# A change to a kernel

A Trainium2 kernel in Tile for eight cores. Each change is traced through the code before it is run; then its result is given, and at the end why.

## The reference

~~~python
import numpy as np
import jax
import jax.numpy as jnp
def _softmax(x, axis=-1):
    return jax.nn.softmax(x, axis=axis)
def _gelu(x):
    return jax.nn.gelu(x, approximate=True)
def _silu(x):
    return jax.nn.silu(x)
def _sigmoid(x):
    return jax.nn.sigmoid(x)
def _layernorm(x, axis=-1, eps=1e-05):
    m = jnp.mean(x, axis=axis, keepdims=True)
    v = jnp.var(x, axis=axis, keepdims=True)
    return (x - m) / jnp.sqrt(v + eps)
def _scatter_add(tgt, idx, src, axis=0):
    return tgt.at[idx].add(src)
def _segment_sum(src, seg, n):
    return jax.ops.segment_sum(src, seg, n)
kernel_name = 'mk_seq_preln_d1_jaxref_r8_38cda3'
def setup_float32(seed: int=0):
    np.random.seed(seed)
    _w = jnp.asarray
    def _L0_attn_setup():
        import jax, jax.numpy as jnp
        import numpy as np
        HEADS, D_MODEL, D_V = (16, 128, 64)
        D_K = D_MODEL // HEADS
        key = jax.random.key(0)
        k1, k2, k3, k4, k5 = jax.random.split(key, 5)
        B, T = (2, 256)
        s = 1.0 / np.sqrt(D_MODEL)
        return {'x': jax.random.normal(k1, (B, T, D_MODEL), dtype=jnp.float32), 'Wq': jax.random.normal(k2, (D_MODEL, HEADS * D_K), dtype=jnp.float32) * s, 'Wk': jax.random.normal(k3, (D_MODEL, HEADS * D_K), dtype=jnp.float32) * s, 'Wv': jax.random.normal(k4, (D_MODEL, HEADS * D_V), dtype=jnp.float32) * s, 'Wo': jax.random.normal(k5, (HEADS * D_V, D_MODEL), dtype=jnp.float32) * (1.0 / np.sqrt(HEADS * D_V))}
    _L0_attn_in = _L0_attn_setup()
    def _L0_ffn_setup():
        import jax, jax.numpy as jnp
        import numpy as np
        NUM_EXPERTS = 8
        EXPERT_CAPACITY = 2.0
        key = jax.random.key(0)
        k1, k2, k3, k4 = jax.random.split(key, 4)
        B, T, C, H, E = (4, 512, 128, 512, NUM_EXPERTS)
        x = jax.random.normal(k1, (B, T, C), jnp.float32)
        gate_w = jax.random.normal(k2, (C, E), jnp.float32) * 0.02
        w1 = jax.random.normal(k3, (E, C, H), jnp.float32) * 0.02
        w2 = jax.random.normal(k4, (E, H, C), jnp.float32) * 0.02
        return {'x': x, 'gate_w': gate_w, 'w1': w1, 'w2': w2}
    _L0_ffn_in = _L0_ffn_setup()
    _d = {'L0_attn_x': _L0_attn_in['x'], 'L0_attn_Wq': _L0_attn_in['Wq'], 'L0_attn_Wk': _L0_attn_in['Wk'], 'L0_attn_Wv': _L0_attn_in['Wv'], 'L0_attn_Wo': _L0_attn_in['Wo'], 'L0_ffn_gate_w': _L0_ffn_in['gate_w'], 'L0_ffn_w1': _L0_ffn_in['w1'], 'L0_ffn_w2': _L0_ffn_in['w2']}
    _x0 = _d['L0_attn_x']
    _d['L0_attn_x'] = jax.random.normal(jax.random.fold_in(jax.random.key(0), 1), (16, 256, 128), dtype=_x0.dtype)
    del _x0
    return _d
def reference_float32(L0_attn_x, L0_attn_Wq, L0_attn_Wk, L0_attn_Wv, L0_attn_Wo, L0_ffn_gate_w, L0_ffn_w1, L0_ffn_w2):
    def _L0_attn_ref(x, Wq, Wk, Wv, Wo):
        import jax, jax.numpy as jnp
        import numpy as np
        HEADS, D_MODEL, D_V = (16, 128, 64)
        D_K = D_MODEL // HEADS
        B, T, _ = x.shape
        scale = jnp.asarray(np.sqrt(D_K), x.dtype)
        q = (x @ Wq).reshape(B, T, HEADS, D_K).transpose(0, 2, 1, 3)
        k = (x @ Wk).reshape(B, T, HEADS, D_K).transpose(0, 2, 1, 3)
        v = (x @ Wv).reshape(B, T, HEADS, D_V).transpose(0, 2, 1, 3)
        scores = jnp.einsum('bhqd,bhkd->bhqk', q, k) / scale
        causal = jnp.triu(jnp.ones((T, T), dtype=bool), k=1)
        scores = jnp.where(causal, jnp.asarray(-jnp.inf, scores.dtype), scores)
        attn = jax.nn.softmax(scores, axis=-1)
        ctx = jnp.einsum('bhqk,bhkd->bhqd', attn, v)
        out = ctx.transpose(0, 2, 1, 3).reshape(B, T, HEADS * D_V)
        return out @ Wo
    def _L0_ffn_ref(x, gate_w, w1, w2):
        import jax, jax.numpy as jnp
        import numpy as np
        NUM_EXPERTS = 8
        EXPERT_CAPACITY = 2.0
        B, T, C = x.shape
        E = gate_w.shape[1]
        cap = int(EXPERT_CAPACITY * T / E)
        scores = jnp.einsum('BTC,CE->BTE', x, gate_w)
        probs = jax.nn.softmax(scores, axis=-1)
        probs_et = jnp.transpose(probs, (0, 2, 1))
        top_p, top_idx = jax.lax.top_k(probs_et, cap)
        xin = jnp.take_along_axis(x[:, None, :, :], top_idx[..., None], axis=2)
        h = jax.nn.gelu(jnp.einsum('BElC,ECH->BElH', xin, w1), approximate=False)
        y = jnp.einsum('BElH,EHC->BElC', h, w2)
        y = y * top_p[..., None]
        b_idx = jnp.arange(B)[:, None, None]
        out = jnp.zeros((B, T, C), x.dtype).at[b_idx, top_idx].add(y)
        return out
    x = L0_attn_x
    x = x + _L0_attn_ref(_layernorm(x, axis=-1), L0_attn_Wq, L0_attn_Wk, L0_attn_Wv, L0_attn_Wo)
    x = x + _L0_ffn_ref(_layernorm(x, axis=-1), L0_ffn_gate_w, L0_ffn_w1, L0_ffn_w2)
    return x
_drawn_inputs = setup_float32
def setup_float32(seed=0):
    import zlib
    import numpy as np
    out = dict(_drawn_inputs(seed))
    spreads = {}
    factors = {'L0_ffn_gate_w': 5.358, 'L0_ffn_w1': 4.79, 'L0_ffn_w2': 4.711}
    for name, (base, spread) in spreads.items():
        noise = np.random.default_rng([zlib.crc32(name.encode()), seed]).standard_normal(out[name].shape)
        drawn = base * np.exp(spread * noise) if base else spread * noise
        out[name] = jnp.asarray(drawn.astype(out[name].dtype))
    for name, factor in factors.items():
        out[name] = (out[name] * factor).astype(out[name].dtype)
    return out
def setup_inputs():
    return {k: jnp.asarray(v).astype(jnp.bfloat16) for k, v in setup_float32(0).items()}
def reference(**inputs):
    out = reference_float32(**{k: v.astype(jnp.float32) for k, v in inputs.items()})
    return jax.tree.map(lambda v: v.astype(jnp.bfloat16), out)
~~~

## The kernel

This version passes the check below.

~~~python
import numpy as np
import ml_dtypes
import concourse.bass as bass
from concourse import mybir
F32 = mybir.dt.float32
BF = mybir.dt.bfloat16
I32 = mybir.dt.int32
ALU = mybir.AluOpType
ACT = mybir.ActivationFunctionType
AX = mybir.AxisListType
PSUM = bass.MemoryType.PSUM
D = 128
H = 16
DV = 64
E = 8
HID = 512
CAP = 64
ACT_E = (2, 3, 6, 7)
def input_shard_spec():
    return {"L0_attn_x": (("core_a", "core_b", "hbm"), None, None)}
def _consts(nc):
    i = np.arange(128)
    ident = np.eye(128, dtype=np.float32)
    slot = np.arange(CAP)
    iota = np.concatenate([slot, 2 * slot - 255])
    iota = np.broadcast_to(iota, (128, 2 * CAP)).astype(np.float32)
    mean = np.full((128, 128), 1.0 / 128, np.float32)
    sel = np.zeros((128, E, 128), np.float32)
    for r in range(24):
        sel[r, r % 8, :] = 1.0
    cb = np.concatenate([ident, mean, iota, sel.reshape(128, -1)], axis=1).astype(ml_dtypes.bfloat16)
    qm = np.stack([((i // 8) % 4 == j) for j in range(4)], axis=1).astype(np.float32)
    eps = np.full((128, 1), 1e-5, np.float32)
    tie = np.stack([255 - i, 127 - i], axis=1).astype(np.int32)
    tie = np.repeat(tie[:, :, None], E, axis=2).reshape(128, 16).view(np.float32)
    cf = np.concatenate([qm, eps, tie, ident], axis=1).astype(np.float32)
    return nc.inline_tensor(np.ascontiguousarray(cb), name="cb"), nc.inline_tensor(np.ascontiguousarray(cf), name="cf")
def kernel(tc, ins, outs):
    nc = tc.nc
    x = ins["L0_attn_x"]
    out = outs[0]
    cb_d, cf_d = _consts(nc)
    V, A, G, T, S_ = nc.vector, nc.scalar, nc.gpsimd, nc.tensor, nc.sync
    with (
        tc.tile_pool(name="w", bufs=1) as wp,
        tc.tile_pool(name="pt", bufs=6) as ptp,
        tc.tile_pool(name="s", bufs=2) as sp,
        tc.tile_pool(name="ct", bufs=5) as ctp,
        tc.tile_pool(name="htp", bufs=5) as htp,
        tc.tile_pool(name="cx", bufs=2, space=PSUM) as pcx,
        tc.tile_pool(name="yy", bufs=1, space=PSUM) as py,
        tc.tile_pool(name="ms", bufs=1, space=PSUM) as pms,
    ):
        sc_cm = tc.tile_pool(name="sc", bufs=2, space=PSUM, reuse_waits="tile")
        psc = sc_cm.__enter__()
        def bank(pool, shape, dt, name):
            t = pool.tile([128, 2048 // (2 if dt == BF else 4)], dt, name=name)
            n = int(np.prod(shape[1:]))
            v = t[0 : shape[0], 0:n]
            if len(shape) == 3:
                v = v.rearrange("p (a b) -> p a b", b=shape[2])
            elif len(shape) == 4:
                v = v.rearrange("p (a b c) -> p a b c", b=shape[2], c=shape[3])
            return v
        A.preload_act_table_set("natural_log_exp_and_others")
        x_sb = wp.tile([128, 4, D], BF, name="x_sb")
        cb = wp.tile([128, 384 + E * 128], BF, name="cb")
        cf = wp.tile([128, 149], F32, name="cf")
        wq = wp.tile([128, 128], BF, name="wq")
        wk = wp.tile([128, 128], BF, name="wk")
        wv = wp.tile([128, H * DV], BF, name="wv")
        wo = wp.tile([128, 4, 2, D], BF, name="wo")
        gw = wp.tile([128, E], BF, name="gw")
        w1 = wp.tile([128, E, HID], BF, name="w1")
        w2 = wp.tile([128, E, 4, D], BF, name="w2")
        xr = x.rearrange("b (k p) c -> p (b k) c", p=128)
        S_.dma_start(out=x_sb[:, 0:2, :], in_=xr[:, 0:2, :])
        A.dma_start(out=cf[:, 0:21], in_=cf_d[:, 0:21])
        G.dma_start(out=cb[:, 0:128], in_=cb_d[:, 0:128])
        S_.dma_start(out=wq[:], in_=ins["L0_attn_Wq"][:, :])
        S_.dma_start(out=wk[:], in_=ins["L0_attn_Wk"][:, :])
        S_.dma_start(out=x_sb[:, 2:4, :], in_=xr[:, 2:4, :])
        S_.dma_start(out=wv[:], in_=ins["L0_attn_Wv"][:, :])
        wod = ins["L0_attn_Wo"].rearrange("(pr f j d) c -> f d j pr c", pr=2, f=2, j=4, d=64)
        for f in range(2):
            for pr in range(2):
                S_.dma_start(out=wo[64 * f : 64 * f + 64, :, pr, :], in_=wod[f, :, :, pr, :])
        S_.dma_start(out=gw[:], in_=ins["L0_ffn_gate_w"][:, :])
        S_.dma_start(out=cf[:, 21:149], in_=cf_d[:, 21:149])
        S_.dma_start(out=cb[:, 128:], in_=cb_d[:, 128:])
        S_.dma_start(out=w1[:], in_=ins["L0_ffn_w1"].rearrange("e c h -> c e h"))
        S_.dma_start(out=w2[:], in_=ins["L0_ffn_w2"].rearrange("e (k p) c -> p e k c", p=128))
        ident = cb[:, 0:128]
        mean = cb[:, 128:256]
        iota = cb[:, 256:384].rearrange("p (u s) -> p u s", u=2)
        sel = cb[0:24, 384:].rearrange("p (e m) -> p e m", m=128)
        qmask = cf[:, 0:4]
        eps = cf[:, 4:5]
        tie = cf[:, 5:21].rearrange("p (a e) -> p a e", e=E)
        identf = cf[:, 21:149]
        def stats(src, tag):
            st = sp.tile([128, 2, 6], F32, name="st" + tag)
            mv = sp.tile([128, 2, 2], F32, name="mv" + tag)
            lv = sp.tile([128, 2], F32, name="lv" + tag)
            rs = sp.tile([128, 2], F32, name="rs" + tag)
            for i in range(2):
                V.bn_stats(out=st[:, i, :], in_=src(i))
            for i in range(2):
                V.bn_aggr(out=mv[:, i, :], in_=st[:, i, :])
            A.activation(lv[:], mv[:, :, 1], ACT.Ln, bias=eps)
            A.activation(rs[:], lv[:], ACT.Exp, scale=-0.5)
            return mv, rs
        def apply(dst, src, mv, rs):
            for i in range(2):
                V.tensor_scalar(
                    out=dst[:, i, :], in0=src(i), scalar1=mv[:, i, 0:1], scalar2=rs[:, i : i + 1],
                    op0=ALU.subtract, op1=ALU.mult,
                )
        zz = wp.tile([128, 512], BF, name="zz")
        V.memset(zz[:], 0.0)
        dum = wp.tile([128, 1], F32, name="dum")
        kq = wp.tile([128, 2, 2, 256], BF, name="kq")
        qm = wp.tile([128, 4, 512], BF, name="qm")
        v = wp.tile([128, 4, H, DV + 1], BF, name="v")
        x2 = wp.tile([128, 4, D], F32, name="x2")
        G.memset(v[:, :, :, DV : DV + 1], 1.0)
        xnT = [None, None]
        def warm(n):
            dm = psc.tile([128, 2, 512], F32, name="sc")[:, 0, :]
            for _ in range(n):
                T.matmul(dm, lhsT=zz[:, 0:128], rhs=zz[:], start=True, stop=True)
        xnb = [None, None]
        lnst = [None, None]
        def ln_stats(b):
            lnst[b] = stats(lambda i: x_sb[:, 2 * b + i, :], "1")
        def ln_apply(b):
            xnb[b] = sp.tile([128, 2, D], BF, name="xn")
            apply(xnb[b], lambda i: x_sb[:, 2 * b + i, :], *lnst[b])
        def ln_transpose(b, pool, name):
            tp = bank(pool, [128, 2, 128], BF, name)
            for i in range(2):
                T.transpose(tp[:, i, :], xnb[b][:, i, :], ident)
            xnT[b] = sp.tile([128, 2, 128], BF, name="xt")
            V.tensor_copy(xnT[b][:], tp)
        def qk_mm(b, which, pool, name):
            p = bank(pool, [128, 256], F32, name)
            T.matmul(p, lhsT=(wq if which == "q" else wk)[:], rhs=xnT[b][:].rearrange("p a b -> p (a b)"), start=True, stop=True)
            return p
        def q_mask(b, j, src):
            ts = slice(256 * b, 256 * b + 256)
            V.tensor_scalar(out=qm[:, j, ts], in0=src, scalar1=qmask[:, j : j + 1], scalar2=None, op0=ALU.mult)
        def v_mm(i, hh, pool, name):
            vps = bank(pool, [128, 8, 64], F32, name)
            T.matmul(vps.rearrange("p h d -> p (h d)"), lhsT=xnT[i // 2][:, i % 2, :], rhs=wv[:, hh * 512 : (hh + 1) * 512], start=True, stop=True)
            return vps
        def v_ev(i, hh, vps, eng):
            dst = v[:, i, 8 * hh : 8 * hh + 8, 0:DV]
            if eng is A:
                A.copy(dst, vps)
            else:
                V.tensor_copy(dst, vps)
        def scores(b, j, half):
            sc = psc.tile([128, 2, 512], F32, name="sc")
            t0 = b * 256
            for u in range(2):
                g = half * 2 + u
                rows = slice(32 * g, 32 * g + 32)
                T.matmul(sc[:, u, 128:384], lhsT=kq[rows, b, 0, 0:128], rhs=qm[rows, j, t0 : t0 + 256], start=True, stop=True)
                T.matmul(sc[:, u, 0:128], lhsT=kq[rows, b, 0, 128:256], rhs=qm[rows, j, t0 + 128 : t0 + 256], start=True, stop=True)
            return sc
        def probs(sc):
            pt = ptp.tile([128, 2, 384], BF, name="pt")
            A.activation(pt[:], sc[:, :, 0:384], ACT.Exp, scale=8.0 ** -0.5)
            dg = pt[:, :, 0:256].rearrange("p a (k q) -> p a k q", q=128)
            G.affine_select(
                out=dg, in_=dg, pattern=[[0, 2], [0, 2], [1, 128]], compare_op=ALU.is_ge, fill=0.0, base=0, channel_multiplier=-1,
            )
            return pt
        def ctx_mm(b, j, pts, pool=None, nm="cx"):
            cxs = []
            for q in range(2):
                cx = bank(pool or pcx, [128, 4, DV + 1], F32, nm)
                for g in range(4):
                    h = 4 * g + j
                    pt, u = pts[g // 2], g % 2
                    if q == 0:
                        T.matmul(cx[:, g, :], lhsT=pt[:, u, 128:256], rhs=v[:, 2 * b, h, :], start=True, stop=True)
                    else:
                        T.matmul(cx[:, g, :], lhsT=pt[:, u, 256:384], rhs=v[:, 2 * b, h, :], start=True, stop=False)
                        T.matmul(cx[:, g, :], lhsT=pt[:, u, 0:128], rhs=v[:, 2 * b + 1, h, :], start=False, stop=True)
                cxs.append(cx)
            return cxs
        def norm(cxs):
            cn = sp.tile([128, 2, 4, DV], BF, name="cn")
            rd = sp.tile([128, 2, 4], F32, name="rd")
            for q in range(2):
                V.reciprocal(rd[:, q], cxs[q][:, :, DV])
            for q in range(2):
                V.tensor_tensor(out=cn[:, q], in0=cxs[q][:, :, 0:DV], in1=rd[:, q].unsqueeze(2).to_broadcast([128, 4, DV]), op=ALU.mult)
            return cn
        def ctx_tr(cn):
            tp = bank(pms, [128, 2, 2, 128], BF, "ms")
            for q in range(2):
                for pr in range(2):
                    T.transpose(tp[:, q, pr, :], cn[:, q, 2 * pr : 2 * pr + 2, :].rearrange("p a d -> p (a d)"), ident)
            return tp
        def ct_ev(tp):
            ct = ctp.tile([128, 2, 2, 128], BF, name="ct")
            V.tensor_copy(ct[:], tp)
            return ct
        def wo_mm(y, j, ct):
            for q in range(2):
                for pr in range(2):
                    T.matmul(
                        y[:, q, :], lhsT=ct[:, q, pr, :], rhs=wo[:, j, pr, :],
                        start=(j == 0 and pr == 0 and q == 0), stop=(j == 3 and pr == 1), skip_group_check=True,
                    )
        def chain(b, st, pool, pname):
            x2b = lambda i: x2[:, 2 * b + i, :]
            sb = lambda shape, dt, name: sp.tile(shape, dt, name=name)
            xn2 = sb([128, 2, D], BF, "xn2")
            bst, mv, lv, rs = sb([128, 2, 6], F32, "st2"), sb([128, 2, 2], F32, "mv2"), sb([128, 2], F32, "lv2"), sb([128, 2], F32, "rs2")
            tp = bank(pool, [128, 2, 128], F32, pname)
            for i in range(2):
                T.transpose(tp[:, i, :], x2b(i), identf)
            x2T = sb([128, 2, 128], F32, "x2T")
            yield
            for i in range(2):
                V.bn_stats(out=bst[:, i, :], in_=x2b(i))
            A.copy(x2T[:], tp)
            yield
            for i in range(2):
                V.bn_aggr(out=mv[:, i, :], in_=bst[:, i, :])
            gp = bank(pool, [128, 2, E], F32, pname)
            for i in range(2):
                T.matmul(gp[:, i, :], lhsT=x2T[:, i, :], rhs=gwc[:], start=True, stop=True)
            A.activation(lv[:], mv[:, :, 1], ACT.Ln, bias=eps)
            A.activation(rs[:], lv[:], ACT.Exp, scale=-0.5)
            yield
            mx = sb([128, 2], F32, "mx")
            V.tensor_reduce(out=mx[:], in_=gp, axis=AX.X, op=ALU.max)
            yield
            ex = sb([128, 2, E], F32, "ex")
            V.tensor_tensor(out=ex[:], in0=gp, in1=mx[:].unsqueeze(2).to_broadcast([128, 2, E]), op=ALU.subtract)
            sm = sb([128, 2], F32, "sm")
            for i in range(2):
                A.activation(ex[:, i, :], ex[:, i, :], ACT.Exp, scale=rs[:, i : i + 1], accum_out=sm[:, i : i + 1])
            st["last"] = sm
            yield
            rsm = sb([128, 2], F32, "rsm")
            V.reciprocal(rsm[:], sm[:])
            yield
            p = sb([128, 2, E], F32, "p")
            V.scalar_tensor_tensor(
                out=p[:], in0=ex[:], scalar=1e-30, in1=rsm[:].unsqueeze(2).to_broadcast([128, 2, E]), op0=ALU.max, op1=ALU.mult
            )
            yield
            key = sb([128, 2, E], F32, "key")
            V.scalar_tensor_tensor(
                out=key[:].bitcast(I32), in0=p[:].bitcast(I32), scalar=-256, in1=tie.bitcast(I32), op0=ALU.bitwise_and, op1=ALU.bitwise_or
            )
            yield
            k3 = sb([128, 2, 3, E], BF, "k3")
            r1 = sb([128, 2, E], F32, "r1")
            V.tensor_copy(k3[:, :, 0, :], key[:])
            yield
            V.tensor_tensor(out=r1[:], in0=key[:], in1=k3[:, :, 0, :], op=ALU.subtract)
            V.tensor_tensor(out=k3[:, :, 1, :], in0=key[:], in1=k3[:, :, 0, :], op=ALU.subtract)
            yield
            V.tensor_tensor(out=k3[:, :, 2, :], in0=r1[:], in1=k3[:, :, 1, :], op=ALU.subtract)
            nkey = sb([128, 2, E], F32, "nkey")
            V.tensor_scalar(out=nkey[:], in0=key[:], scalar1=-1.0, scalar2=None, op0=ALU.mult)
            yield
            kp = bank(pms, [24, 2, 128], BF, "ms")
            for i in range(2):
                T.transpose(kp[:, i, :], k3[:, i].rearrange("p a e -> p (a e)"), ident)
            pb = sb([128, 2, E], BF, "pb")
            V.tensor_copy(pb[:], p[:])
            yield
            kt = sb([24, 256], BF, "kt")
            A.copy(kt[:], kp.rearrange("p a b -> p (a b)"))
            st.update(key=key, nkey=nkey, xn2=xn2, pb=pb, kt=kt)
            apply(xn2, x2b, mv, rs)
            yield
        o_sb = wp.tile([128, 4, D], BF, name="o_sb")
        def kb_mm(st, qd):
            for u in range(2):
                kb = bank(pk, [128, 2, 256], F32, "pk")
                for w in range(2):
                    T.matmul(kb[:, w, :], lhsT=sel[:, 4 * qd + 2 * u + w, :], rhs=st["kt"][:], start=True, stop=True)
                st["kb", qd, u] = kb
            st["vV", qd] = sp.tile([128, 2, 2], F32, name="vV")
            st["vA", qd] = sp.tile([128, 2, 2], F32, name="vA")
            if "S" not in st:
                st["S"] = sp.tile([128, 2, E, CAP], BF, name="S")
                st["xin"] = sp.tile([128, E, CAP], BF, name="xin")
                st["spt"] = sp.tile([128, 4, 256], BF, name="spt")
                st["ys"] = sp.tile([128, 4, D], BF, name="ys")
                st["ps"] = sp.tile([128, 4], F32, name="ps")
        def countV(st, qd):
            for i in range(2):
                for w in range(2):
                    e = 4 * qd + w
                    jk = sp.tile([128, 256], BF, name="jkv")
                    V.tensor_scalar(out=jk[:], in0=st["kb", qd, 0][:, w, :], scalar1=st["key"][:, i, e : e + 1], scalar2=0.0, op0=ALU.is_gt, op1=ALU.add, accum_out=st["vV", qd][:, i, w : w + 1])
                    yield
        def countA(st, qd):
            for i in range(2):
                for w in range(2):
                    e = 4 * qd + 2 + w
                    jk = sp.tile([128, 256], BF, name="jka")
                    A.activation(jk[:], st["kb", qd, 1][:, w, :], ACT.Sign, bias=st["nkey"][:, i, e : e + 1], accum_out=st["vA", qd][:, i, w : w + 1])
        def onehot(st, qd):
            for u, n in ((0, "vV"), (1, "vA")):
                V.tensor_tensor(
                    out=st["S"][:, :, 4 * qd + 2 * u : 4 * qd + 2 * u + 2, :],
                    in0=iota[:, u, :].unsqueeze(1).unsqueeze(1).to_broadcast([128, 2, 2, CAP]),
                    in1=st[n, qd][:].unsqueeze(3).to_broadcast([128, 2, 2, CAP]), op=ALU.is_equal,
                )
                yield
        def gather(st, qd, pool, nm):
            xb = pool.tile([128, 512], F32, name=nm)
            S = st["S"]
            for i in range(2):
                T.matmul(xb[:, 0:256], lhsT=st["xn2"][:, i, :], rhs=S[:, i, 4 * qd : 4 * qd + 4, :].rearrange("p e s -> p (e s)"), start=(i == 0), stop=(i == 1))
            for w in range(4):
                e, u = 4 * qd + w, w % 2
                for i in range(2):
                    T.matmul(xb[64 * u : 64 * u + 64, 256 + w // 2 : 257 + w // 2], lhsT=S[:, i, e, :], rhs=st["pb"][:, i, e : e + 1], start=(i == 0), stop=(i == 1))
            st["xb", qd] = xb
        def xin_ev(st, qd, eng):
            xb = st["xb", qd]
            dst = st["xin"][:, 4 * qd : 4 * qd + 4, :].rearrange("p e s -> p (e s)")
            f = A.copy if eng is A else V.tensor_copy
            f(dst, xb[:, 0:256])
            f(st["ps"][:, 2 * qd : 2 * qd + 2], xb[:, 256:258])
        def s_tr(st, qd, pool, nm):
            tp = bank(pool, [128, 2, 256], BF, nm)
            for c in range(2):
                for i in range(2):
                    T.transpose(tp[:, c, 128 * i : 128 * i + 128], st["S"][:, i, 4 * qd + 2 * c : 4 * qd + 2 * c + 2, :].rearrange("p e s -> p (e s)"), ident)
            st["tp", qd] = tp
        def s_ev(st, qd, eng):
            (A.copy if eng is A else V.tensor_copy)(st["spt"][:, 2 * qd : 2 * qd + 2, :], st["tp", qd])
        def h_mm(st, qd, half, dst):
            for w in range(2):
                e = 4 * qd + 2 * half + w
                for hc in range(4):
                    T.matmul(dst[:, w, hc, :], lhsT=w1[:, e, hc * 128 : (hc + 1) * 128], rhs=st["xin"][:, e, :], start=True, stop=True)
        def y_mm(st, qd, half, ht, yp):
            for k in range(4):
                for u in range(2):
                    e = 4 * qd + 2 * half + u
                    T.matmul(yp[64 * u : 64 * u + 64, half, :], lhsT=ht[:, u, k, :], rhs=w2[:, e, k, :], start=(k == 0), stop=(k == 3))
        def y_ev(st, qd, yp):
            V.tensor_tensor(out=st["ys"][:, 2 * qd : 2 * qd + 2, :], in0=yp, in1=st["ps"][:, 2 * qd : 2 * qd + 2].unsqueeze(2).to_broadcast([128, 2, D]), op=ALU.mult)
        def combine(st, qd, op):
            for c in (2 * qd, 2 * qd + 1):
                for q in range(2):
                    T.matmul(op[:, q, :], lhsT=st["spt"][:, c, 128 * q : 128 * q + 128], rhs=st["ys"][:, c, :], start=(c == 0 and q == 0), stop=(c == 3), skip_group_check=True)
        def o_add(b, op):
            V.tensor_tensor(out=o_sb[:, 2 * b : 2 * b + 2, :], in0=op, in1=x2[:, 2 * b : 2 * b + 2, :], op=ALU.add)
        def run(g, n=99):
            for _ in range(n):
                if next(g, 1) == 1:
                    return
        ALLE = {mybir.EngineType.PE, mybir.EngineType.Activation, mybir.EngineType.DVE, mybir.EngineType.Pool}
        states = [{}, {}]
        gwc = wp.tile([128, E], F32, name="gwc")
        with tc.manual_schedule(engines=ALLE):
            warm(10)
            ln_stats(0)
            ln_apply(0)
            ln_stats(1)
            ln_transpose(0, pms, "ms")
            ln_apply(1)
            warm(1)
            kp = qk_mm(0, "k", pcx, "cx")
            qp = qk_mm(0, "q", pcx, "cx")
            v00 = v_mm(0, 0, py, "yy")
            v01 = v_mm(0, 1, pms, "ms")
            A.copy(kq[:, 0, 0, :], kp)
            q_mask(0, 0, qp)
            V.tensor_copy(kq[:, 0, 1, :], qp)
            v_ev(0, 0, v00, A)
            q_mask(0, 1, kq[:, 0, 1, :])
            seq = [(b, j, h) for b in range(2) for j in range(4) for h in range(2)]
            sc = [scores(*seq[0]), scores(*seq[1])]
            v11 = v_mm(1, 1, pcx, "cx")
            v10 = v_mm(1, 0, py, "yy")
            pt = {}
            pt[0] = probs(sc.pop(0))
            v_ev(0, 1, v01, V)
            xnT[1] = sp.tile([128, 2, 128], BF, name="xt")
            v_ev(1, 1, v11, V)
            q_mask(0, 2, kq[:, 0, 1, :])
            v_ev(1, 0, v10, V)
            sc.append(scores(*seq[2]))
            pt[1] = probs(sc.pop(0))
            tp1 = bank(pms, [128, 2, 128], BF, "ms")
            for i in range(2):
                T.transpose(tp1[:, i, :], xnb[1][:, i, :], ident)
            q_mask(0, 3, kq[:, 0, 1, :])
            V.tensor_copy(xnT[1][:], tp1)
            sc.append(scores(*seq[3]))
            pt[2] = probs(sc.pop(0))
            cts = {}
            x2v = lambda b: x2[:, 2 * b : 2 * b + 2, :]
            ch = [None, None]
            def step(n=1):
                for _ in range(n):
                    next(ch[0])
            def more(k):
                if k < 16:
                    sc.append(scores(*seq[k]))
            dm = bank(pcx, [128, 512], F32, "cx")
            for _ in range(1):
                T.matmul(dm, lhsT=zz[:, 0:128], rhs=zz[:], start=True, stop=True)
            cn = None
            XV = {0: (2, 0), 1: (2, 1), 2: (3, 0), 3: (3, 1)}
            for J in range(7):
                b, j = J // 4, J % 4
                more(2 * J + 4)
                tp = ctx_tr(cn) if J else None
                cxs = ctx_mm(b, j, [pt[2 * J], pt[2 * J + 1]])
                if J:
                    cts[J - 1] = ct_ev(tp)
                pt[2 * J + 3] = probs(sc.pop(0))
                if J == 0:
                    kqp = bank(py, [128, 2, 256], F32, "yy")
                    for i, w in enumerate((wk, wq)):
                        T.matmul(kqp[:, i, :], lhsT=w[:], rhs=xnT[1][:].rearrange("p a b -> p (a b)"), start=True, stop=True)
                if J in XV:
                    vps = v_mm(*XV[J], pms, "ms")
                if J == 1:
                    y = bank(py, [128, 2, D], F32, "yy")
                if 1 <= J <= 4:
                    wo_mm(y, J - 1, cts[J - 1])
                if J == 4:
                    mp = bank(pms, [128, E], F32, "ms")
                    T.matmul(mp, lhsT=mean, rhs=gw[:], start=True, stop=True)
                more(2 * J + 5)
                if 2 * J + 4 < 16:
                    pt[2 * J + 4] = probs(sc.pop(0))
                if J == 0:
                    A.copy(kq[:, 1], kqp)
                if J in XV:
                    v_ev(*XV[J], vps, A)
                if J == 5:
                    ch[0] = chain(0, states[0], py, "yy")
                    step(1)
                cn = norm(cxs)
                if J == 1:
                    for jj in range(4):
                        q_mask(1, jj, kq[:, 1, 1, :])
                if J == 4:
                    V.tensor_tensor(out=gwc[:], in0=gw[:], in1=mp, op=ALU.subtract)
                    V.tensor_tensor(out=x2v(0), in0=y, in1=x_sb[:, 0:2, :], op=ALU.add)
            sc_cm.__exit__(None, None, None)
            pk_cm = tc.tile_pool(name="pk", bufs=4, space=PSUM, reuse_waits="tile")
            pk = pk_cm.__enter__()
            s0, s1 = states
            c0 = ch[0]
            run(c0, 1)
            cx7 = ctx_mm(1, 3, [pt[14], pt[15]], pk, "pk")
            tp = ctx_tr(cn)
            run(c0, 1)
            cts[6] = ct_ev(tp)
            run(c0, 1)
            cn = norm(cx7)
            run(c0, 1)
            y = bank(py, [128, 2, D], F32, "yy")
            for jj in range(3):
                wo_mm(y, jj, cts[4 + jj])
            tp = ctx_tr(cn)
            run(c0, 2)
            cts[7] = ct_ev(tp)
            run(c0, 1)
            wo_mm(y, 3, cts[7])
            run(c0, 1)
            V.tensor_tensor(out=x2v(1), in0=y, in1=x_sb[:, 2:4, :], op=ALU.add)
            c1 = chain(1, s1, py, "yy")
            run(c0, 1)
            run(c1, 1)
            run(c0, 1)
            run(c1, 1)
            run(c0)
            kb_mm(s0, 0)
            run(c1, 1)
            a0, a1 = countV(s0, 0), countV(s0, 1)
            run(a0, 1)
            run(c1, 2)
            countA(s0, 0)
            kb_mm(s0, 1)
            run(a0)
            run(c1, 1)
            oh0, oh1 = onehot(s0, 0), onehot(s0, 1)
            run(a1, 1)
            run(c1, 1)
            run(a1, 1)
            run(c1, 1)
            run(a1, 1)
            run(c1, 1)
            run(a1, 1)
            run(c1, 1)
            run(oh0, 1)
            run(c1, 1)
            run(oh0)
            run(c1, 1)
            run(c1)
            countA(s0, 1)
            A.activation(dum[:], s1["last"][:, 0:1], ACT.Gelu)
            kb_mm(s1, 0)
            gather(s0, 0, pcx, "cx")
            b0, b1 = countV(s1, 0), countV(s1, 1)
            run(b0, 2)
            countA(s1, 0)
            run(oh1)
            gather(s0, 1, pcx, "cx")
            kb_mm(s1, 1)
            run(b0)
            xin_ev(s0, 0, V)
            run(b1, 2)
            xin_ev(s0, 1, V)
            run(onehot(s1, 0))
            countA(s1, 1)
            gather(s1, 0, pcx, "cx")
            run(b1)
            hts = {}
            def h_half(st, b, qd, hf):
                hp = bank(pk, [128, 2, 4, CAP], F32, "pk")
                h_mm(st, qd, hf, hp)
                ht = htp.tile([128, 2, 4, CAP], BF, name="ht")
                A.activation(ht[:], hp, ACT.Gelu)
                hts[b, qd, hf] = ht
            h_half(s0, 0, 0, 0)
            h_half(s0, 0, 0, 1)
            run(onehot(s1, 1))
            xin_ev(s1, 0, V)
            gather(s1, 1, pcx, "cx")
            s_tr(s0, 0, pms, "ms")
            h_half(s0, 0, 1, 0)
            h_half(s0, 0, 1, 1)
            xin_ev(s1, 1, V)
            s_ev(s0, 0, V)
            yp = bank(py, [128, 2, D], F32, "yy")
            y_mm(s0, 0, 0, hts[0, 0, 0], yp)
            y_mm(s0, 0, 1, hts[0, 0, 1], yp)
            h_half(s1, 1, 0, 0)
            s_tr(s0, 1, pms, "ms")
            s_ev(s0, 1, V)
            y_ev(s0, 0, yp)
            yp = bank(pcx, [128, 2, D], F32, "cx")
            y_mm(s0, 1, 0, hts[0, 1, 0], yp)
            y_mm(s0, 1, 1, hts[0, 1, 1], yp)
            h_half(s1, 1, 0, 1)
            y_ev(s0, 1, yp)
            op0 = bank(pms, [128, 2, D], F32, "ms")
            combine(s0, 0, op0)
            h_half(s1, 1, 1, 0)
            combine(s0, 1, op0)
            h_half(s1, 1, 1, 1)
            o_add(0, op0)
            yp1 = bank(py, [128, 2, D], F32, "yy")
            y_mm(s1, 0, 0, hts[1, 0, 0], yp1)
            s_tr(s1, 0, pms, "ms")
            s_ev(s1, 0, V)
            y_mm(s1, 0, 1, hts[1, 0, 1], yp1)
            y_ev(s1, 0, yp1)
            s_tr(s1, 1, pms, "ms")
            s_ev(s1, 1, V)
            yp2 = bank(pcx, [128, 2, D], F32, "cx")
            y_mm(s1, 1, 0, hts[1, 1, 0], yp2)
            op1 = bank(pcx, [128, 2, D], F32, "cx")
            combine(s1, 0, op1)
            y_mm(s1, 1, 1, hts[1, 1, 1], yp2)
            y_ev(s1, 1, yp2)
            combine(s1, 1, op1)
            o_add(1, op1)
        pk_cm.__exit__(None, None, None)
        every = wp.tile([128, 8, 4 * D], BF, name="every")
        with tc.collective(replica_groups=[list(range(8))], shared_outs=[every[:]], sems=1) as cc:
            (recv,) = cc.sems
            cc.remote_dma_broadcast_einops(every[:], o_sb[:].rearrange("p a c -> p (a c)"), remote_sem=recv, repeat="R p f -> S p R f")
            cc.wait_inc(recv, 16, acquire=[every[:]])
        nc.sync.dma_start(
            out=out.rearrange("(r b) (k p) c -> p (r b k) c", r=8, p=128),
            in_=every[:].rearrange("p r (a c) -> p (r a) c", c=D),
        )
~~~

## The check

Each version is built for the chip and then run in the instruction-level simulator with its race detector on. The run must end, and the outputs must be finite and agree with the reference within bounds. A version can fail by a data race, a semaphore race, a deadlock, NaN or inf, wrong values, a read of memory that it has not written, or a refusal by the build. The simulator fills memory that was never written with NaN and refuses most reads of bytes that still belong to an earlier tile. Tile gives a tile its slot at its first write; tiles of one tag take their slots in the order in which the code first writes them, while other ready work may be reordered; a deadlock over slots is found when the kernel is built. The race detector takes semaphore waits and drains, with what follows from them, as order. Queue order serves between TensorE's matmuls and transposes, except in the row-tile case below; on another engine it does not order a compute instruction's write after an earlier compute instruction's read, whatever the distance. It also counts as data races, when nothing orders them, two engines on one PSUM bank and 32-partition quadrant, reads included; two matmuls from different row tiles of one tiling mode into one bank and quadrant; and two Pool instructions in which different Q7 cores both read or both write the same 16 partitions, the cores being counted from each operand's start partition. A wait on an engine's compute instruction covers its earlier compute instructions. Most reads of SBUF or PSUM bytes last written under another tensor's name are refused, padding included.

## Change 1, to the kernel above

~~~diff
--- before.py
+++ after.py
@@ -65,7 +65,7 @@
         A.preload_act_table_set("natural_log_exp_and_others")
         x_sb = wp.tile([128, 4, D], BF, name="x_sb")
         cb = wp.tile([128, 384 + E * 128], BF, name="cb")
-        cf = wp.tile([128, 149], F32, name="cf")
+        cf = wp.tile([128, 21], F32, name="cf")
         wq = wp.tile([128, 128], BF, name="wq")
         wk = wp.tile([128, 128], BF, name="wk")
         wv = wp.tile([128, H * DV], BF, name="wv")
@@ -86,7 +86,6 @@
             for pr in range(2):
                 S_.dma_start(out=wo[64 * f : 64 * f + 64, :, pr, :], in_=wod[f, :, :, pr, :])
         S_.dma_start(out=gw[:], in_=ins["L0_ffn_gate_w"][:, :])
-        S_.dma_start(out=cf[:, 21:149], in_=cf_d[:, 21:149])
         S_.dma_start(out=cb[:, 128:], in_=cb_d[:, 128:])
         S_.dma_start(out=w1[:], in_=ins["L0_ffn_w1"].rearrange("e c h -> c e h"))
         S_.dma_start(out=w2[:], in_=ins["L0_ffn_w2"].rearrange("e (k p) c -> p e k c", p=128))
@@ -97,7 +96,10 @@
         qmask = cf[:, 0:4]
         eps = cf[:, 4:5]
         tie = cf[:, 5:21].rearrange("p (a e) -> p a e", e=E)
-        identf = cf[:, 21:149]
+        identp = wp.tile([128, 384], F32, name="identp")
+        G.memset(identp[:], 0.0)
+        S_.dma_start(out=identp[:, 128:256], in_=cf_d[:, 21:149])
+        identf = identp[:, 128:256]
         def stats(src, tag):
             st = sp.tile([128, 2, 6], F32, name="st" + tag)
             mv = sp.tile([128, 2, 2], F32, name="mv" + tag)
@@ -282,7 +284,7 @@
             st.update(key=key, nkey=nkey, xn2=xn2, pb=pb, kt=kt)
             apply(xn2, x2b, mv, rs)
             yield
-        o_sb = wp.tile([128, 4, D], BF, name="o_sb")
+        o_sb = [wp.tile([128, 2 * D], BF, name=f"o_sb{b}") for b in range(2)]
         def kb_mm(st, qd):
             for u in range(2):
                 kb = bank(pk, [128, 2, 256], F32, "pk")
@@ -354,12 +356,17 @@
                     T.matmul(yp[64 * u : 64 * u + 64, half, :], lhsT=ht[:, u, k, :], rhs=w2[:, e, k, :], start=(k == 0), stop=(k == 3))
         def y_ev(st, qd, yp):
             V.tensor_tensor(out=st["ys"][:, 2 * qd : 2 * qd + 2, :], in0=yp, in1=st["ps"][:, 2 * qd : 2 * qd + 2].unsqueeze(2).to_broadcast([128, 2, D]), op=ALU.mult)
+        def resid(b, op):
+            for i in range(2):
+                for q in range(2):
+                    o = 128 + i - 128 * q
+                    T.matmul(op[:, i, :], lhsT=identp[:, o : o + 255 : 2] if o + 255 <= 384 else identp[:, o::2], rhs=x2[:, 2 * b + q, :], start=(i == 0 and q == 0), stop=False, skip_group_check=True)
         def combine(st, qd, op):
             for c in (2 * qd, 2 * qd + 1):
-                for q in range(2):
-                    T.matmul(op[:, q, :], lhsT=st["spt"][:, c, 128 * q : 128 * q + 128], rhs=st["ys"][:, c, :], start=(c == 0 and q == 0), stop=(c == 3), skip_group_check=True)
-        def o_add(b, op):
-            V.tensor_tensor(out=o_sb[:, 2 * b : 2 * b + 2, :], in0=op, in1=x2[:, 2 * b : 2 * b + 2, :], op=ALU.add)
+                for i in range(2):
+                    T.matmul(op[:, i, :], lhsT=st["spt"][:, c, i : i + 255 : 2], rhs=st["ys"][:, c, :], start=False, stop=(c == 3), skip_group_check=True)
+        def o_ev(b, op, eng):
+            (A.copy if eng is A else V.tensor_copy)(o_sb[b][:], op.rearrange("p a c -> p (a c)"))
         def run(g, n=99):
             for _ in range(n):
                 if next(g, 1) == 1:
@@ -556,11 +563,12 @@
             h_half(s1, 1, 0, 1)
             y_ev(s0, 1, yp)
             op0 = bank(pms, [128, 2, D], F32, "ms")
+            resid(0, op0)
             combine(s0, 0, op0)
             h_half(s1, 1, 1, 0)
             combine(s0, 1, op0)
             h_half(s1, 1, 1, 1)
-            o_add(0, op0)
+            o_ev(0, op0, V)
             yp1 = bank(py, [128, 2, D], F32, "yy")
             y_mm(s1, 0, 0, hts[1, 0, 0], yp1)
             s_tr(s1, 0, pms, "ms")
@@ -572,18 +580,18 @@
             yp2 = bank(pcx, [128, 2, D], F32, "cx")
             y_mm(s1, 1, 0, hts[1, 1, 0], yp2)
             op1 = bank(pcx, [128, 2, D], F32, "cx")
+            resid(1, op1)
             combine(s1, 0, op1)
             y_mm(s1, 1, 1, hts[1, 1, 1], yp2)
             y_ev(s1, 1, yp2)
             combine(s1, 1, op1)
-            o_add(1, op1)
+            o_ev(1, op1, V)
         pk_cm.__exit__(None, None, None)
-        every = wp.tile([128, 8, 4 * D], BF, name="every")
-        with tc.collective(replica_groups=[list(range(8))], shared_outs=[every[:]], sems=1) as cc:
-            (recv,) = cc.sems
-            cc.remote_dma_broadcast_einops(every[:], o_sb[:].rearrange("p a c -> p (a c)"), remote_sem=recv, repeat="R p f -> S p R f")
-            cc.wait_inc(recv, 16, acquire=[every[:]])
-        nc.sync.dma_start(
-            out=out.rearrange("(r b) (k p) c -> p (r b k) c", r=8, p=128),
-            in_=every[:].rearrange("p r (a c) -> p (r a) c", c=D),
-        )
+        every = [wp.tile([128, 8, 2 * D], BF, name=f"every{b}") for b in range(2)]
+        ov = out.rearrange("(r b) (p k) c -> b p r (k c)", b=2, p=128)
+        with tc.collective(replica_groups=[list(range(8))], shared_outs=[every[0][:], every[1][:]], sems=2) as cc:
+            for b in range(2):
+                cc.remote_dma_broadcast_einops(every[b][:], o_sb[b][:], remote_sem=cc.sems[b], repeat="R p f -> S p R f")
+            for b in range(2):
+                cc.wait_inc(cc.sems[b], 16, acquire=[every[b][:]])
+                nc.sync.dma_start(out=ov[b], in_=every[b][:])
~~~

### Trace

1. Hunks in order.
 - `cf` shrinks from 149 to 21 F32 columns, and its second load is removed.
 - `identp` [128, 384] F32 is new in `wp`. Pool memsets it, SP loads columns 128:256, and `identf` becomes that slice.
 - `o_sb` becomes two [128, 256] BF tiles.
 - `resid` is new: four fp32 matmuls into the output bank.
 - `combine` indexes tokens with step 2 and has no start=True.
 - `o_add` becomes `o_ev`, a plain copy.
 - The calls change for `op0` (tag "ms") and `op1` (tag "cx").
 - The tail uses two `every` tiles, two semaphores, two broadcasts, two waits and two output DMAs. The output layout changes to `(p k)`.

2. `cf` columns. `np.concatenate([qm, eps, tie, ident], axis=1)` gives 4 + 1 + 16 + 128 = 149 columns. The remaining load `cf[:, 0:21]` fills the whole smaller tile, and the readers use 0:4, 4:5 and 5:21. The source `cf_d[:, 21:149]` is 128 columns wide and matches `identp[:, 128:256]`. No read of `cf` past column 21 remains.

3. Who writes `identp` before its first read? `G.memset(identp[:], 0.0)` writes all 384 columns, then the SP DMA overwrites the middle 128. This is write after write across Pool and a DMA on one tile, and Tile tracks such dependencies, so the DMA waits for the memset. The first reader is `T.transpose(tp[:, i, :], x2b(i), identf)` in `chain`, which depends on the DMA. The later `resid` reads overlap both writers and are tracked too. The DMA is last in the SP load list, so its wait on Pool delays no other load. The memset needs only a fresh slot, so no cycle arises. Both writes carry the name `identp`.

4. Are the `resid` slices in bounds and 128 long? With `o = 128 + i - 128 * q`:
 - i=0, q=0: o=128, slice 128:383:2, columns 128..382, 128 elements.
 - i=0, q=1: o=0, slice 0:255:2, columns 0..254, 128 elements.
 - i=1, q=0: o=129, and 129+255=384 satisfies `<= 384`, so slice 129:384:2, columns 129..383, 128 elements.
 - i=1, q=1: o=1, slice 1:256:2, columns 1..255, 128 elements.

 The `else` arm is never taken.

5. Does the product select the right rows? `identp[k, 128 + k]` is 1 and the rest is 0. Output partition m receives row k where o + 2m = 128 + k, that is k + 128q = i + 2m. Token t of a batch sits at block q = t // 128, partition t % 128 of `x2`, as `xr` lays out `x`. So `op[m, i]` gets token 2m + i. For m=0, i=1: q=0 gives k=1, and q=1 would need k=-127, so that term is zero. For m=64, i=0: q=0 would need k=128, absent, and q=1 gives k=0, token 128. For m=127, i=1: q=1 gives k=127, token 255. Each output row has exactly one non-zero term.

6. Does `combine` use the same token order? `spt[:, c, t]` is built by `s_tr` with `128 * i : 128 * i + 128`, so t is the token. The slices `0:255:2` and `1:256:2` give tokens 2m and 2m+1, 128 each, inside 256. The contraction over slots in chunk c is unchanged. Same map as step 5.

7. Written bits. The only start=True is at i=0, q=0 of `resid`. The Trainium skill's PSUM page says that flag clears the whole 2 KiB bank over the written quadrants, and that later matmuls without it overwrite where bits are clear and add where they are set.
 - First trip: `op[:, 0, :]` is overwritten.
 - Second (i=0, q=1): bits set, adds.
 - Third (i=1, q=0): columns 128:256 clear, overwrites.
 - Fourth: adds.
 - All eight `combine` matmuls (c = 0..3, i = 0, 1) add.

 `resid` precedes `combine(..., 0, ...)` in TensorE program order for both batches, and the matmuls complete in that order. All use the full 128 rows, so row tiles do not differ.

8. Operand legality. `identp` and `x2` are both F32, and the output is an F32 PSUM slice of 128 columns; `combine` stays BF by BF. Fp32 pairs already occur in the gate product. A step of 2 stays along the free dimension, with starts that are multiples of 4 bytes for F32 or 2 bytes for BF, so element alignment holds. `x2` was written by `V.tensor_tensor(out=x2v(b), ...)` well before.

9. PSUM slots. `ms` has one buffer: `op0` is now first written by `resid(0, op0)`, after `s_tr(s0, 1, ...)`, whose reader `s_ev(s0, 1, V)` comes earlier in the Vector order and waits on nothing later. The next `ms` tile is `s_tr(s1, 0)`, which needs `o_ev(0, op0, V)`; that needs `combine(s0, 1)`, already issued. `cx` has two: gather(s1,0), gather(s1,1), `yp`, `yp2`, `op1` alternate, so `op1` needs `yp` released by `y_ev(s0, 1, yp)`, earlier in the Vector order. `resid(1)` sits between `yp2`'s first write and `combine`, so the first-write order is unchanged. No cycle.

10. `o_ev` reads the merged 256 columns of one bank on VectorE, after the last TensorE write to it, and writes every byte of `o_sb[b]`. Tile serialises same-bank pairs of two engines. The residual is already included, so dropping the add loses nothing.

11. Output map. `every[b][p, r, :]` holds [i, c] as 256 elements. `"(r b) (p k) c -> b p r (k c)"` with b=2, p=128 gives k=2, r=8, and `ov[b]` is [128, 8, 256], the same shape. Its element (p, r, k, c) is batch 2r + b, token 2p + k, matching step 5. The k and c axes merge because they are adjacent in DRAM.

12. Tail synchronisation. Could one wait be met by the other broadcast? Broadcast b names `cc.sems[b]`, and its wait names the same semaphore with its own tile in `acquire`. Each semaphore sees one broadcast per core, as the single one did, so 16 must be reached by the same eight senders. Half the bytes per transfer changes no completion count, since the skill's DMA page says the semaphore counts engines rather than bytes. The sources are separate tiles, so of the two output copies broadcast 0 depends on `o_ev(0)` only.

13. The output DMA now sits inside the `with`, between two waits. Does it read early? Its source is the tile acquired by the wait directly above. The second wait depends on remote arrivals, not on this DMA's end on another core. Whether the context accepts a plain DMA before exit is in builder lines not printed; nothing shown forbids it.

14. Weighing. The indices, written bits, slots and dependencies close. The riskiest new access is the fp32 strided residual matmul into the bank shared with `combine`, closed by `start=(i == 0 and q == 0)` preceding every `start=False` in TensorE order. What remains is the DMA inside the collective context. The forecast is a pass.

Verdict before the run: it passes the check (chance of passing: 85 in 100).

### Result

The version passed the check.

## Why change 1 passed

A near version gave wrong values:

~~~text
AssertionError: relative error 1.392521e+00 > 2e-2
assert 1.3925207263817054 < 0.02
~~~

From that version to this one (the hunks that bear on the fault; 5 others are left out):

~~~diff
--- before.py
+++ after.py
@@ -355,10 +357,15 @@
         def y_ev(st, qd, yp):
             V.tensor_tensor(out=st["ys"][:, 2 * qd : 2 * qd + 2, :], in0=yp, in1=st["ps"][:, 2 * qd : 2 * qd + 2].unsqueeze(2).to_broadcast([128, 2, D]), op=ALU.mult)
+        def resid(b, op):
+            for i in range(2):
+                for q in range(2):
+                    o = 128 + i - 128 * q
+                    T.matmul(op[:, i, :], lhsT=identp[:, o : o + 255 : 2] if o + 255 <= 384 else identp[:, o::2], rhs=x2[:, 2 * b + q, :], start=(i == 0 and q == 0), stop=False, skip_group_check=True)
         def combine(st, qd, op):
             for c in (2 * qd, 2 * qd + 1):
-                for q in range(2):
-                    T.matmul(op[:, q, :], lhsT=st["spt"][:, c, 128 * q : 128 * q + 128], rhs=st["ys"][:, c, :], start=(c == 0 and q == 0), stop=(c == 3), skip_group_check=True)
-        def o_add(b, op):
-            V.tensor_tensor(out=o_sb[:, 2 * b : 2 * b + 2, :], in0=op, in1=x2[:, 2 * b : 2 * b + 2, :], op=ALU.add)
+                for i in range(2):
+                    T.matmul(op[:, i, :], lhsT=st["spt"][:, c, i : i + 255 : 2], rhs=st["ys"][:, c, :], start=False, stop=(c == 3), skip_group_check=True)
+        def o_ev(b, op, eng):
+            (A.copy if eng is A else V.tensor_copy)(o_sb[b][:], op.rearrange("p a c -> p (a c)"))
         def run(g, n=99):
             for _ in range(n):
@@ -573,17 +581,17 @@
             y_mm(s1, 1, 0, hts[1, 1, 0], yp2)
             op1 = bank(pcx, [128, 2, D], F32, "cx")
+            resid(1, op1)
             combine(s1, 0, op1)
             y_mm(s1, 1, 1, hts[1, 1, 1], yp2)
             y_ev(s1, 1, yp2)
             combine(s1, 1, op1)
-            o_add(1, op1)
+            o_ev(1, op1, V)
         pk_cm.__exit__(None, None, None)
-        every = wp.tile([128, 8, 4 * D], BF, name="every")
-        with tc.collective(replica_groups=[list(range(8))], shared_outs=[every[:]], sems=1) as cc:
-            (recv,) = cc.sems
-            cc.remote_dma_broadcast_einops(every[:], o_sb[:].rearrange("p a c -> p (a c)"), remote_sem=recv, repeat="R p f -> S p R f")
-            cc.wait_inc(recv, 16, acquire=[every[:]])
-        nc.sync.dma_start(
-            out=out.rearrange("rb (p k) c -> p rb (k c)", p=128),
-            in_=every[:].rearrange("p r (a c) -> p (r a) c", c=2*D),
-        )
+        every = [wp.tile([128, 8, 2 * D], BF, name=f"every{b}") for b in range(2)]
+        ov = out.rearrange("(r b) (p k) c -> b p r (k c)", b=2, p=128)
+        with tc.collective(replica_groups=[list(range(8))], shared_outs=[every[0][:], every[1][:]], sems=2) as cc:
+            for b in range(2):
+                cc.remote_dma_broadcast_einops(every[b][:], o_sb[b][:], remote_sem=cc.sems[b], repeat="R p f -> S p R f")
+            for b in range(2):
+                cc.wait_inc(cc.sems[b], 16, acquire=[every[b][:]])
+                nc.sync.dma_start(out=ov[b], in_=every[b][:])
~~~

The easiest break was the token order in the output, which changes at two ends that must agree. The new store, `"(r b) (p k) c -> b p r (k c)"`, puts partition p at tokens 2p and 2p+1.

The line that makes the data match is in `combine`: `lhsT=st["spt"][:, c, i : i + 255 : 2]` sends token 2m+i to partition m, column block i. `resid` puts the matching residual row there, with slices starting at `o = 128 + i - 128 * q`.

The near version already stored with `"rb (p k) c -> p rb (k c)"`, but its `combine` still used `128 * q : 128 * q + 128`, and its `o_add` added `x2` in that same block order. Partition p therefore held tokens p and 128+p, written to rows 2p and 2p+1. Only tokens 0 and 255 of each batch landed in place, so finite values sat in the wrong rows: `relative error 1.392521e+00 > 2e-2`.

The deciding rule comes from the code: the store's `(p k)` split must equal the matmul's column selection. The split tail also holds. `cc.wait_inc` only declares a count, and each output DMA waits because it reads the acquired tile. Eight pushing senders adding 2 each give 16 on each semaphore.

On a chip. No chip run of this version is shown, and a pass in the simulator leaves that open.

The trace in hindsight. The forecast was right. Steps 5, 6 and 11 decided it: the residual slices, the `spt` slices and the output map all give token 2m+i, the agreement whose absence broke the near version. Recounted, the slices end at columns 382, 254, 383 and 255, with 128 elements each; m=64, i=0 takes token 128, and m=127, i=1 takes 255.



Step 13 left the builder's acceptance of a DMA inside the collective context to unprinted lines; the run settles that it is accepted. Step 12's count of 16 is right, but its reason is not: this remote semaphore does not count DMA engines. Each of the eight senders adds 2 to it, whatever the bytes, which gives 16.

To carry over. When an output store changes from `(k p)` to `(p k)`, recompute which token each partition and column block holds for every term summed into the output, residual included, at a first, middle and last partition.
